# A change to a kernel

A Trainium2 kernel in raw Bass. Each change is traced through the code before it is run; then its result is given, and at the end why.

## The kernel

This version passes the check below. Parts that the changes do not touch are left out, as marked.

~~~python
from contextlib import ExitStack, contextmanager
import concourse.bass as bass
from concourse import mybir
from concourse.alu_op_type import AluOpType as ALU
ACT = mybir.ActivationFunctionType
AX = mybir.AxisListType.X
F32 = mybir.dt.float32
BF16 = mybir.dt.bfloat16
I32 = mybir.dt.int32
ds = bass.ds
P = 128
NB, SEQ, D = 32, 256, 128
TPB = SEQ // P
NT = NB * TPB
UT = 4
U = UT * P
# ... lines 17 to 19 left out
CB = INNER // P
# ... lines 21 to 24 left out
NH, HD = 16, 8
# ... lines 26 to 46 left out
OFF, NPACK = {}, 0
# ... lines 48 to 113 left out
def build(nc, x_in, pack_in, maskb_in, w0_in, w1_in, w3_in, out, ktab, ychan, q_stack, k_stack, ones_rows, v_ones,
          m_parts, xs1, xs3, ys):
    ctx = ExitStack()
    with ctx:
# ... lines 118 to 122 left out
        def sb(name, shape, dt=F32, stack=ctx):
            return stack.enter_context(nc.sbuf_tensor(name, shape, dt))
        def bank(name, stack, n=1):
# ... lines 126 to 234 left out
        attns = {t: dict(
            {k: sig(f"{t}_{k}", n) for k, n in (
                ("s1", units), ("mx", units), ("mf", 1), ("ms", 3), ("ml", 1), ("mt", 1), ("mc", 1), ("mout", 16), ("min", 16),
                ("vp", 2), ("s2", NH), ("ex", NH), ("pv", 4), ("ev", 2), ("tu", 2), ("rec", 2), ("on", 2), ("ot", 1),
# ... lines 239 to 250 left out
        def count(dve, src, first, n, *written):
            dve.wait_ge(*written)
            for t in range(n):
                dve.bn_stats(bn6[:, ds(first + t, 1), :], src[:, ds(first + t, 1), :])
# ... lines 255 to 290 left out
        def norm_tiles(dve, done, dst, src, first, n, r, ready_to_write, extra=None):
# ... lines 292 to 294 left out
            for t in range(n):
                ins = dve.tensor_scalar(dst[:, t, :], src[:, ds(first + t, 1), :].rearrange("p o d -> p (o d)"),
                                        mean[:, ds(first + t, 1)], r[:, ds(first + t, 1)], ALU.subtract, ALU.mult)
# ... lines 298 to 304 left out
        SI, SJ = 8, SEQ // 8
        QUAD = P // 4
        rows_of = ((2, xs1), (1, xs3))
        with ExitStack() as st:
# ... lines 309 to 311 left out
            far = sb("k_far", [P, P, SI], stack=st)
# ... lines 313 to 318 left out
            k_ones = sb("k_ones", [3 * NH, SEQ], BF16, stack=st)
# ... lines 320 to 324 left out
            with nc.Block() as block:
                c0 = n_chain[0]
                @block.vector
                def _(dve):
# ... lines 329 to 338 left out
                    rates = rate[:, :].unsqueeze(2)
                    dve.tensor_tensor(far[:, :, :], rates.to_broadcast([P, P, SI]),
                                      c("tvec").rearrange("p (i j) -> p i j", j=SJ)[:, :, 0].unsqueeze(1).to_broadcast([P, P, SI]),
                                      ALU.mult).then_inc(k_spaced, 1)
                    dve.tensor_tensor(near[:, :, :], rates.to_broadcast([P, P, SJ]),
                                      c("tvec", 0, SJ).unsqueeze(1).to_broadcast([P, P, SJ]), ALU.mult).then_inc(k_spaced, 1)
                    dve.wait_ge(k_decayed, 1)
                    dve.wait_ge(k_gained, 1)
                    dve.tensor_tensor(far[:, :, :], far[:, :, :], gain[:, :].unsqueeze(2).to_broadcast([P, P, SI]), ALU.mult
# ... lines 348 to 358 left out
                def _(pe):
# ... lines 360 to 366 left out
                    half = at_col[:, :, :, :].rearrange("p b (h q) j -> p (b h) (q j)", h=2)
                    for n in range(2 * CB):
                        pe.matmul(ps_k[:, n, :], at_row[:, :, :].rearrange("p g i -> p (g i)"), half[:, n, :],
# ... lines 370 to 372 left out
                    for q in range(QUAD):
                        for g in range(4):
                            for b in range(CB):
                                rows = slice(NSTATE * b, NSTATE * (b + 1))
                                n, col = 2 * b + q // (QUAD // 2), q % (QUAD // 2) * SJ
                                ins = pe.matmul(ps_k[QUAD * g:QUAD * g + SI, n, col:col + SJ], far[rows, 4 * q + g, :],
                                                near[rows, 4 * q + g, :], start=False, stop=True, skip_group_check=True)
                    ins.then_inc(k_summed, 1)
                @block.scalar
                def _(act):
# ... lines 383 to 385 left out
                    act.activation(far[:, :, :], far[:, :, :], ACT.Exp, scale=-1.0).then_inc(k_decayed, 1)
# ... lines 387 to 405 left out
                def _(sp):
# ... lines 407 to 413 left out
                    for g in range(4):
                        to = bass.AP(ktab.tensor, ktab.offset + g * (P + SEQ) + P, [[SJ, SI], [4 * (P + SEQ), CB * QUAD], [1, SJ]])
                        sp.dma_start(to, ksb[QUAD * g:QUAD * g + SI, :, :].rearrange("p n (q j) -> p (n q) j", j=SJ)
# ... lines 417 to 421 left out
        with ExitStack() as st_u:
# ... lines 423 to 507 left out
            with ExitStack() as st:
# ... lines 509 to 511 left out
                SLOTS = 4
# ... lines 513 to 581 left out
        with ExitStack() as st:
# ... lines 583 to 594 left out
            with pool.loop_block(NU) as block:
# ... lines 596 to 632 left out
                def _(gp):
                    def biased(n, j, r):
                        gp.wait_ge(*c_grown.now(n, 1))
                        xs = x_res[:, ds(n * UT, UT), :]
                        gp.tensor_tensor(xs, xs, every_row("outb").unsqueeze(1).to_broadcast([P, UT, D]), ALU.add
# ... lines 638 to 684 left out
        def route(tag, src, weights, bias, n_out, logits, h_all=None, affine=None, fetch=None):
            fr, lg, kept, aff, put = routes[tag]
            S = 3
            with ExitStack() as st:
# ... lines 689 to 692 left out
                with pool.loop_block(NU) as block:
# ... lines 694 to 702 left out
                    def _(dve):
                        def normed(n, j, r):
# ... lines 705 to 711 left out
                            dve.tensor_tensor(nrm[j][:, :, :], nrm[j][:, :, :],
                                              affine[0].unsqueeze(1).to_broadcast([P, UT, D]), ALU.mult).then_inc(aff.sem, 1)
                            dve.wait_ge(*aff.now(n, 2))
                            dve.tensor_tensor(nrm[j][:, :, :], nrm[j][:, :, :],
                                              affine[1].unsqueeze(1).to_broadcast([P, UT, D]), ALU.add
                                              ).then_inc(fr.nrm.sem, 1)
                        def keep(n, j, r):
                            dve.wait_ge(*lg.now(n, 1))
                            to, got = logits[:, ds(n * UT, UT), :], ps_l[:, j, 0:UT * n_out].rearrange("p (t e) -> p t e", t=UT)
                            if bias is None:
                                ins = dve.tensor_copy(to, got)
                            else:
                                ins = dve.tensor_tensor(to, got, bias.unsqueeze(1).to_broadcast([P, UT, n_out]), ALU.add)
# ... lines 725 to 749 left out
        def softmax_rows(dve, lg, out_e, m, s, n):
            link(dve, dve.tensor_reduce(m, lg, AX, ALU.max))
            link(dve, dve.tensor_tensor(out_e, lg, m.unsqueeze(2).to_broadcast([P, NT, n]), ALU.subtract))
# ... lines 753 to 758 left out
        with ExitStack() as st_d:
# ... lines 760 to 762 left out
            with ExitStack() as st:
                mx = sb("d_max", [P, NT], stack=st)
# ... lines 765 to 773 left out
                with nc.Block() as block:
                    k0, p0 = n_chain[0], n_pe[0]
                    @block.vector
                    def _(dve):
                        link(dve, dve.memset(zero[:, :], 0.0))
                        softmax_rows(dve, score[:, :, :], score[:, :, :], mx[:, :], rs[:, :], E0)
                        link(dve, dve.tensor_tensor(score[:, :, :], score[:, :, :],
                                                    rs[:, :].unsqueeze(2).to_broadcast([P, NT, E0]), ALU.mult))
# ... lines 782 to 800 left out
                        for g in range(NG):
                            half = ps_p[:, g // 2, (g % 2) * SEQ:(g % 2 + 1) * SEQ]
                            link(dve, dve.tensor_copy(pv[:, g], half.rearrange("p (h b e) -> p h b e", h=TPB, b=8)))
# ... lines 804 to 823 left out
            SLOTS = E0 * CAP
            with ExitStack() as st_x:
                xg = sb("xg", [P, E0, NB, CAP], stack=st_x)
                with ExitStack() as st:
# ... lines 828 to 831 left out
                    with pool.loop_block(NB // S) as block:
                        @block.vector
                        def _(dve):
                            with dve.Fori(0, NB // S) as i:
                                for j in range(S):
                                    norm_tiles(dve, g_n, nrm[j], x_res, (i * S + j) * TPB, TPB, rstd,
                                               g_mm.last(i, j + 1))
                                    for h in range(TPB):
                                        pl = place[:, ds((i * S + j) * TPB + h, 1), :].rearrange("p o e -> p (o e)")
                                        ins = dve.tensor_tensor(hot[j][:, h], pl.unsqueeze(2).to_broadcast([P, E0, CAP]),
                                                                c("iota").unsqueeze(1).to_broadcast([P, E0, CAP]),
# ... lines 843 to 880 left out
                        def at(i, n):
                            return xe[:, ds(i * (2 * NB * CAP) + n * 512, 512)]
# ... lines 883 to 940 left out
                with ExitStack() as st:
# ... lines 942 to 953 left out
                    with pool.loop_block(NB) as block:
                        @block.vector
                        def _(dve):
                            def normed(n, j, r):
                                norm_tiles(dve, fr_f.nrm, nrm, x_res, n * TPB, TPB, rstd, fr_f.tps.last(n, 1))
                            def weighted(n, j, r):
                                dve.wait_ge(*f_pt.last(n, 2))
                                for h in range(TPB):
                                    pl = place[:, ds(n * TPB + h, 1), :].rearrange("p o e -> p (o e)")
                                    dve.tensor_tensor(hot[:, h], pl.unsqueeze(2).to_broadcast([P, E0, CAP]),
                                                      c("iota").unsqueeze(1).to_broadcast([P, E0, CAP]),
                                                      ALU.is_equal).then_inc(f_h0.sem, 1)
                                for h in range(TPB):
                                    dve.wait_ge(*f_h0.now(n, h + 1))
                                    sc = score[:, ds(n * TPB + h, 1), :].rearrange("p o e -> p (o e)")
                                    dve.tensor_tensor(hot[:, h], hot[:, h], sc.unsqueeze(2).to_broadcast([P, E0, CAP]),
# ... lines 970 to 1192 left out
        def sorted_experts(tag, sel, weight, src, xs, w, w_in, f_dim, func, normed=None):
# ... lines 1194 to 1201 left out
            with ExitStack() as st:
# ... lines 1203 to 1207 left out
                with ExitStack() as sta:
# ... lines 1209 to 1220 left out
                    with nc.Block() as block:
# ... lines 1222 to 1227 left out
                        def _(dve):
# ... lines 1229 to 1240 left out
                            link(dve, dve.tensor_tensor(step_of[:, :, :],
                                                        cum[:, :, NT - 1].unsqueeze(2).to_broadcast([P, n_exp, NT]),
                                                        edge[:, :].unsqueeze(1).to_broadcast([P, n_exp, NT]), ALU.is_gt))
# ... lines 1244 to 1251 left out
                            link(dve, dve.tensor_tensor(loc[:, :, :], loc[:, :, :],
                                                        base[:, :].unsqueeze(1).to_broadcast([P, NT, n_exp]), ALU.add))
# ... lines 1254 to 1261 left out
                            link(dve, dve.tensor_tensor(past[:, :, :],
                                                        c("tvec", 0, n_tiles).unsqueeze(2).to_broadcast([P, n_tiles, n_exp - 1]),
                                                        tend[:, 0:n_exp - 1].unsqueeze(1).to_broadcast([P, n_tiles, n_exp - 1]),
# ... lines 1265 to 1404 left out
                with ExitStack() as ste:
# ... lines 1406 to 1431 left out
                    with pool.loop_block(n_tiles) as block:
# ... lines 1433 to 1446 left out
                        def _(dve):
# ... lines 1448 to 1454 left out
                            def step(n, j, r, ahead, now, behind):
# ... lines 1456 to 1459 left out
                                if ahead and j % 4 == 3:
                                    m, rm = next_of(j, r, 1)
                                    g = m // 4
                                    to = xt[:, 4 * g:4 * g + 4, D + 1]
                                    for half in (2 * g, 2 * g + 1):
                                        dve.wait_ge(*e_load[half].now(rm, 16))
                                    dve.wait_ge(*e_key.now(rm, g - 1))
                                    dve.scalar_tensor_tensor(empty[g][:, :], to, float(spare),
# ... lines 1468 to 1472 left out
                                    dve.tensor_tensor(key[g][:, :], empty[g][:, :], to, ALU.add).then_inc(e_key.sem, 1)
# ... lines 1474 to 1537 left out
        def collect(tag, choices, acc):
            loads, adds = collects[tag]
            S = len(loads)
            with ExitStack() as st:
                CT = 2 * UT
                steps = NT // CT // S
                got = [sb(f"{tag}_got{j}", [P, choices, CT, D], stack=st) for j in range(S)]
                of_choice = [ys[k * NB * SEQ:(k + 1) * NB * SEQ, :].rearrange("(p t) d -> p t d", p=P) for k in range(choices)]
                with pool.loop_block(steps) as block:
                    @block.sync
                    def _(sp):
                        with sp.Fori(0, steps) as i:
                            for j in range(S):
                                sp.wait_ge(*adds[j].last(i, choices))
                                for k in range(choices):
                                    sp.dma_start(got[j][:, k], of_choice[k][:, ds((i * S + j) * CT, CT), :]
                                                 ).then_inc(loads[j].sem, 16)
                    @block.vector
                    def _(dve):
                        with dve.Fori(0, steps) as i:
                            for k in range(choices):
                                for j in range(S):
# ... lines 1560 to 1563 left out
                                    dve.tensor_tensor(xs_u, xs_u, got[j][:, k], ALU.add).then_inc(adds[j].sem, 1)
                            for j in range(S):
                                count(dve, acc, (i * S + j) * CT, CT, *adds[j].now(i, choices))
        def pick(dve, sel, lg, m, w3, n):
            link(dve, dve.tensor_reduce(m, lg, AX, ALU.max))
            link(dve, dve.tensor_tensor(sel, lg, m.unsqueeze(2).to_broadcast([P, NT, n]), ALU.is_equal))
            rank = c("rank", 0, n).unsqueeze(1).to_broadcast([P, NT, n])
            link(dve, dve.tensor_tensor(sel, sel, rank, ALU.mult))
            link(dve, dve.tensor_reduce(w3, sel, AX, ALU.max))
            link(dve, dve.tensor_tensor(sel, sel, w3.unsqueeze(2).to_broadcast([P, NT, n]), ALU.is_equal))
        def over_tiles(v, n):
            return v.unsqueeze(2).to_broadcast([P, NT, n])
        stats(x_res)
        with ExitStack() as st1:
            h_all = sb("h_all1", [P, NT * P], stack=st1)
            s1, s2 = (sb(f"m1_sel{j}", [P, NT, E1], stack=st1) for j in range(2))
# ... lines 1580 to 1583 left out
            with ExitStack() as st:
                t1 = sb("m1_t", [P, NT], stack=st)
                with nc.Block() as block:
                    k0 = n_chain[0]
                    @block.vector
                    def _(dve):
                        pick(dve, s1[:, :, :], lg[:, :, :], m1[:, :], t1[:, :], E1)
                        link(dve, dve.scalar_tensor_tensor(lg[:, :, :], s1[:, :, :], -BIG, lg[:, :, :], ALU.mult, ALU.add))
# ... lines 1592 to 1602 left out
            sorted_experts("e1", (s1[:, :, :], s2[:, :, :]), (m1[:, :], m2[:, :]), x_res, xs1, w, w1_in, F1, ACT.Gelu,
# ... lines 1604 to 1607 left out
        SLOTS = 4
        VW = HD + 1
        def project(tag, src, w, buffers, load, keep=None, clear=False):
            fr, s = projections[tag]
            with ExitStack() as st:
# ... lines 1613 to 1618 left out
                v1 = [sb(f"{tag}_v{j}", [P, UT, NH, HD + 1], stack=st) for j in range(S)]
# ... lines 1620 to 1622 left out
                with pool.loop_block(NU) as block:
                    k_set = n_chain[0] + S
                    @block.vector
                    def _(dve):
# ... lines 1627 to 1642 left out
                        def split_on(n, j, r):
# ... lines 1644 to 1649 left out
                            to, got = v1[j][:, :, :, 0:HD], ps_v[:, 0, :].rearrange("p (t h e) -> p t h e", t=UT, h=NH)
                            if w["bv"] is None:
                                ins = dve.tensor_copy(to, got)
                            else:
                                bv = w["bv"].rearrange("p (h e) -> p h e", h=NH).unsqueeze(1).to_broadcast([P, UT, NH, HD])
                                ins = dve.tensor_tensor(to, got, bv, ALU.add)
                            ins.then_inc(s["vc"].sem, 1)
                        staggered(dve, NU, S, (0, normed), (2, split_on), (1, split))
                        if clear:
                            dve.wait_ge(loaded, 32)
                            link(dve, dve.tensor_copy(buffers["mskb"][:, :], buffers["msk"][:, :]))
                    if clear:
                        @block.gpsimd
                        def _(gp):
                            for u in range(SLOTS):
                                gp.memset(buffers["sk"][u][:, :, :], 0.0).then_inc(cleared, 1)
                                gp.memset(buffers["sq"][u][:, :, :], 0.0).then_inc(cleared, 1)
                    if keep is not None:
                        @block.gpsimd
                        def _(gp):
                            def kept(n, j, r):
                                gp.wait_ge(*fr.nrm.now(n, 1))
                                gp.tensor_tensor(keep[0][:, ds(n * UT, UT), :], nrm[j][:, :, :],
                                                 keep[1].unsqueeze(1).to_broadcast([P, UT, D]), ALU.add
# ... lines 1674 to 1712 left out
                    def _(sp):
                        sp.wait_ge(chained, k_set)
                        def store(n, j, r):
                            sp.wait_ge(*s["lo"].now(n, 2))
                            row = 0
                            for i in range(3):
                                to = [d.rearrange("h e a t -> (h e) a t")[:, row:row + 3 - i, ds(n * U, U)]
                                      for d in (q_stack, k_stack)]
                                sp.dma_start(to[0], parts[j][:, 0, 0:3 - i, :]).then_inc(s["stored"][j].sem, 16)
                                sp.dma_start(to[1], parts[j][:, 1, i:i + 1, :].to_broadcast([P, 3 - i, U])
# ... lines 1723 to 1726 left out
                                         v1[j][:, :, :, :].rearrange("p t h e -> p t (h e)")
                                         ).then_inc(s["v_stored"][j].sem, 16)
                        if clear:
                            sp.dma_start(buffers["msk"][:, :], maskb_in).then_inc(loaded, 16)
                        staggered(sp, NU, S, (0, store))
                        if clear:
                            sp.wait_ge(cleared, 2 * SLOTS)
                            for u in range(SLOTS):
                                sp.dma_start(buffers["sk"][u][KR:KM, :, :], ones_rows).then_inc(ones_in, 16)
                        for j in range(SLOTS * SEQ // U):
                            sp.wait_ge(*s["stored"][j].now(0, PARTS))
                            sp.wait_ge(*s["v_stored"][j].now(0, 16))
                        for u in range(SLOTS):
                            load(sp, u, u, first_in[tag.replace("p", "h")][u])
                        for j in range(S):
                            last = len(range(j, NU, S)) - 1
                            sp.wait_ge(*s["stored"][j].now(last, PARTS))
                            sp.wait_ge(*s["v_stored"][j].now(last, 16))
        HG = 4
        GROUPS = NH // HG
        BLOCKS = GROUPS // 2
        def attend(tag, causal, dst, w, buffers, load):
            s = attns[tag]
            scale = HD ** -0.5
            SW = SEQ + P if causal else TPB * SEQ
            UNITS = s["mx"].per
            def at(name, b, k):
                return s[name].now(b, k)
            def head(h):
                g, j = h // HG, h % HG
                return 8 * (g // 2) + 2 * j + g % 2
            with ExitStack() as st:
                sq, sk, mskb = (buffers[n] for n in ("sq", "sk", "mskb"))
                vb = [sb(f"{tag}_vb{u}", [P, TPB, NH, VW], stack=st) for u in range(SLOTS)]
                vp = [sb(f"{tag}_vp{n}", [P, TPB, NH, 32], stack=st) for n in range(2)]
                nm = [sb(f"{tag}_nm{n}", [P, NH, TPB], stack=st) for n in range(2)]
                mpart = sb(f"{tag}_mpart", [P, TPB, 3, NH], BF16, stack=st)
                mrest = sb(f"{tag}_mrest", [P, TPB, NH], stack=st)
                mT = sb(f"{tag}_mT", [3 * NH, SEQ], BF16, stack=st)
                pt = [sb(f"{tag}_pt{n}", [P, HG, SW], stack=st) for n in range(2)]
                sums = [sb(f"{tag}_sums{n}", [P, SEQ], stack=st) for n in range(BLOCKS)]
                rec = sb(f"{tag}_rec", [P, TPB, 8], stack=st)
                on = sb(f"{tag}_on", [P, TPB, NH, HD], stack=st)
# ... lines 1770 to 1777 stand in the diff
                ps_mf = bank(f"{tag}_ps_m", st)
                ps_o, ps_m = ps_of[:, 0, 0:SEQ], ps_mf[:, 0, 0:SEQ]
                def run(eng, step):
                    for b in range(-2, 1):
                        step(b, b % SLOTS, b // SLOTS, first=True, turn=b >= -1, body=b >= 0, tail=False)
                    with eng.Fori(0, (NB - 4) // SLOTS) as i:
                        for v in range(1, SLOTS + 1):
                            step(i * SLOTS + v, v % SLOTS, i + v // SLOTS, first=True, turn=True, body=True, tail=True)
                    for b in range(NB - 3, NB + 1):
                        step(b, b % SLOTS, b // SLOTS, first=b + 2 < NB, turn=b + 1 < NB, body=b < NB, tail=True)
                def ahead(u, r, n):
                    return (u + n) % SLOTS, r + (u + n) // SLOTS
                with pool.loop_block(NB) as block:
                    k_set = n_chain[0] + 4
                    @block.sync
                    def _(sp):
                        def load_values(b, u, up):
                            sp.dma_start(vb[u][:, :, :, :].rearrange("p t h e -> p t (h e)"),
                                         v_ones[ds(b * TPB, TPB)].rearrange("t p w -> p t w")).then_inc(up, 16)
                        def step(b, u, r, first, turn, body, tail):
                            if first and tail and not (isinstance(b, int) and b + 3 >= NB):
                                sp.wait_ge(*at("pv", b, 0))
                                slot = ahead(u, r, 3)[0]
                                load(sp, b + 3, slot, s["loaded"][slot].sem)
                                load_values(b + 3, slot, s["loaded"][slot].sem)
                            if turn:
                                sp.wait_ge(*at("mc", b + 1, 1))
                                sp.wait_ge(*at("min", b + 1, 0))
                                sp.dma_start(m_parts.rearrange("a h t -> (a h) t"), mT[:, :]).then_inc(s["mout"].sem, 16)
                                sp.wait_ge(*at("mout", b + 1, 16))
                                sp.dma_start(sq[ahead(u, r, 1)[0]][KR:KM, :, :], m_parts).then_inc(s["min"].sem, 16)
                        for b in range(SLOTS):
                            load_values(b, b, first_v[tag])
                        run(sp, step)
                    @block.vector
                    def _(dve):
                        for n in range(2):
                            link(dve, dve.memset(vp[n][:, :, :, :], 0.0))
                        link(dve, dve.memset(zero[:, :], 0.0))
                        link(dve, dve.tensor_copy(identb[:, :], ident))
                        def maximum(b, u, k):
                            n = u % 2
                            dve.wait_ge(*at("s1", b, k + 1))
                            if k == 0:
                                dve.wait_ge(*at("ml", b, -1))
                            pair = ps_1[:, 2 * (k % 2):2 * (k % 2) + 2, :]
                            if not causal:
# ... lines 1825 to 1835 stand in the diff
                            dve.wait_ge(*at("tu", b, k + 1))
                            dve.wait_ge(*at("on", b, k))
                            dve.reciprocal(rec[:, :, :], tv[:, :, :, HD]).then_inc(s["rec"].sem, 1)
                            dve.wait_ge(*at("rec", b, k + 1))
                            if k == 0:
                                dve.wait_ge(*at("ot", b, 0))
                            dve.tensor_tensor(on[:, :, 8 * k:8 * (k + 1), :], tv[:, :, :, 0:HD],
                                              rec[:, :, :].unsqueeze(3).to_broadcast([P, TPB, 8, HD]), ALU.mult
                                              ).then_inc(s["on"].sem, 1)
                        def added(b):
                            dve.wait_ge(*at("out", b, 1))
                            xd = dst[:, ds(b * TPB, TPB), :]
                            dve.tensor_tensor(xd, xd, ps_m.rearrange("p (t d) -> p t d", t=TPB), ALU.add
# ... lines 1849 to 1855 stand in the diff
                                if k == UNITS - 1 and tail:
# ... lines 1857 to 1866 stand in the diff
                    @block.gpsimd
                    def _(gp):
                        gp.wait_ge(chained, k_set)
# ... lines 1870 to 1876 stand in the diff
                            gp.tensor_tensor(mrest[:, :, :], neg, mpart[:, :, 0, :], ALU.subtract).then_inc(done.sem, 1)
                            gp.wait_ge(*at("ms", b, 2))
                            gp.tensor_tensor(mpart[:, :, 1, :], mrest[:, :, :], none, ALU.add).then_inc(done.sem, 1)
                            gp.wait_ge(*at("ms", b, 3))
                            gp.tensor_tensor(mpart[:, :, 2, :], mrest[:, :, :], mpart[:, :, 1, :], ALU.subtract
                                             ).then_inc(s["ml"].sem, 1)
                        def spread_values(b, u, r):
                            n = u % 2
                            if isinstance(b, int) and b < SLOTS:
                                gp.wait_ge(first_v[tag], 16 * SLOTS)
                            else:
                                gp.wait_ge(*s["loaded"][u].last(r, 64))
                            for half in range(2):
                                heads = slice(half, NH, 2)
                                gp.tensor_tensor(vp[n][:, :, heads, 16 * half:16 * half + VW], vb[u][:, :, heads, :],
                                                 zero[:, 0:1].unsqueeze(2).unsqueeze(3).to_broadcast([P, TPB, NH // 2, VW]), ALU.add
                                                 ).then_inc(s["vp"].sem, 1)
                        def step(b, u, r, first, turn, body, tail):
                            if turn:
                                nxt = ahead(u, r, 1)
                                split_max(b + 1, nxt[0] % 2)
                                if tail:
                                    gp.wait_ge(*at("pv", b, 0))
                                spread_values(b + 1, *nxt)
                        run(gp, step)
                    @block.tensor
                    def _(pe):
                        pe.wait_ge(chained, k_set)
                        pe.wait_ge(ones_in, 16 * SLOTS)
                        def unit_free(b, u, r, k):
                            if k == 0 and isinstance(b, int) and b < SLOTS:
                                pe.wait_ge(first_in[tag][u], 48)
                                if b == 2:
                                    pe.wait_ge(first_in[tag][3], 48)
                            elif k == 0:
                                pe.wait_ge(*s["loaded"][u].last(r, 64))
                            pe.wait_ge(*at("mx", b, k - 1))
                        def pair_scores(b, u, r, k):
                            unit_free(b, u, r, k)
                            for h in (2 * k, 2 * k + 1):
                                for q in range(TPB):
# ... lines 1918 to 1964 stand in the diff
                                                    start=True, stop=True)
                            ins.then_inc(s["s2"].sem, 1)
                        def weigh(b, u, g):
                            pe.wait_ge(*at("ex", b, HG * (g + 1)))
                            if g % 2 == 0:
                                pe.wait_ge(*at("ev", b, g // 2))
                            if g == 0:
                                pe.wait_ge(*at("vp", b, 2))
                            for t in range(TPB):
                                q0 = t * P if causal else 0
                                for j in range(HG):
                                    ins = pe.matmul(ps_o[32 * j:32 * (j + 1), q0:], vp[u % 2][:, t, head(HG * g + j), :],
                                                    pt[g % 2][:, j, t * SEQ:(t + 1) * SEQ - q0],
                                                    start=(g % 2 == 0 and t == 0), stop=(g % 2 == 1 and t == TPB - 1),
                                                    skip_group_check=True)
                            ins.then_inc(s["pv"].sem, 1)
                        def turn_sums(b, k):
                            pe.wait_ge(*at("ev", b, k + 1))
                            for q in range(TPB):
                                ins = pe.transpose(ps_m[:, q * P:(q + 1) * P], sums[k][:, q * P:(q + 1) * P], ident)
                            ins.then_inc(s["tu"].sem, 1)
                        def turn_max(b):
                            pe.wait_ge(*at("ml", b, 1))
                            for q in range(TPB):
                                ins = pe.matmul(ps_m[0:3 * NH, q * P:(q + 1) * P],
                                                mpart[:, q, :, :].rearrange("p a h -> p (a h)"), identb[:, :], start=True, stop=True)
                            ins.then_inc(s["mt"].sem, 1)
                        def turn_out(b):
                            pe.wait_ge(*at("on", b, BLOCKS))
                            for q in range(TPB):
                                ins = pe.transpose(ps_m[:, q * P:(q + 1) * P],
                                                   on[:, q, :, :].rearrange("p h e -> p (h e)"), ident)
                            ins.then_inc(s["ot"].sem, 1)
                        def project_out(b):
                            pe.wait_ge(*at("otc", b, 1))
                            for t in range(TPB):
                                ins = pe.matmul(ps_m[:, t * D:(t + 1) * D], oT[:, t * P:(t + 1) * P], w["o"], start=True, stop=True)
                            ins.then_inc(s["out"].sem, 1)
                        def step(b, u, r, first, turn, body, tail):
                            later = ahead(u, r, 2)
                            for h in range(NH):
                                g, j = h // HG, h % HG
                                if body:
                                    scores(b, u, h)
                                if j == 2:
                                    if g and body:
# ... lines 2011 to 2017 stand in the diff
                                if h == 5 and turn:
                                    if tail:
                                        pe.wait_ge(*at("on", b - 1, 1))
# ... lines 2021 to 2032 stand in the diff
                        run(pe, step)
                    @block.scalar
                    def _(act):
                        def weights(b, h):
                            g, j = h // HG, h % HG
                            act.wait_ge(*at("s2", b, h + 1))
                            if j == 0:
                                act.wait_ge(*at("pv", b, g - 1))
                            act.activation(pt[g % 2][:, j, :], ps_2[:, h % 2, 0:SW], ACT.Exp, scale=scale).then_inc(s["ex"].sem, 1)
                        def keep_sums(b, k):
                            act.wait_ge(*at("pv", b, 2 * k + 2))
                            act.wait_ge(*at("tu", b, k - 1))
                            act.activation(sums[k][:, :], ps_o, ACT.Copy).then_inc(s["ev"].sem, 1)
                        def step(b, u, r, first, turn, body, tail):
                            for h in range(NH):
                                if body:
                                    weights(b, h)
                                if h == 3 and tail:
                                    keep_sums(b - 1, 1)
                                if h == 5 and turn:
                                    act.wait_ge(*at("mt", b + 1, 1))
                                    act.wait_ge(*at("mout", b + 1, 0))
                                    act.activation(mT[:, :], ps_m[0:3 * NH, :], ACT.Copy).then_inc(s["mc"].sem, 1)
                                if h == 11 and body:
                                    keep_sums(b, 0)
                                if h == 12 and tail:
                                    act.wait_ge(*at("ot", b - 1, 1))
                                    act.wait_ge(*at("out", b - 1, 0))
                                    act.activation(oT[:, :], ps_m, ACT.Copy).then_inc(s["otc"].sem, 1)
                        run(act, step)
        stats(x_res)
        heads_in = dict(
            sq=[sb(f"h_sq{u}", [P, NH, SEQ], BF16) for u in range(SLOTS)],
            sk=[sb(f"h_sk{u}", [P, NH, SEQ], BF16) for u in range(SLOTS)])
        stm = ExitStack()
        heads_in["msk"] = sb("h_msk", [P, 3 * P], stack=stm)
        heads_in["mskb"] = sb("h_mskb", [P, 3 * P], BF16, stack=stm)
        def load_heads(sp, b, u, up):
            cols = ds(b * SEQ, SEQ)
            sp.dma_start(heads_in["sq"][u][0:KR, :, :], q_stack.rearrange("h e a t -> (e a) h t")[:, :, cols]).then_inc(up, 16)
            sp.dma_start(heads_in["sk"][u][0:KR, :, :], k_stack.rearrange("h e a t -> (e a) h t")[:, :, cols]).then_inc(up, 16)
            sp.dma_start(heads_in["sq"][u][KR:KM, :, :], heads_in["sk"][0][64:64 + KM - KR, :, :]).then_inc(up, 16)
        with ExitStack() as st2:
            w_qkv = sb("w_qkv2", [P, 3, D], stack=st2)
            with ExitStack() as st:
                w_turned = sb("w_turned2", [64, D], stack=st)
                ps_w = bank("w_ps2", st, 4)
                with nc.Block() as block:
                    k0, p0 = n_chain[0], n_pe[0]
                    @block.tensor
                    def _(pe):
# ... lines 2084 to 2086 left out
                        for n, name in ((1, "wuk"), (2, "wuv")):
                            first = OFF[name][0]
                            ins = pe.matmul(ps_w[:, 1 + n, 0:D], w_turned[32:64, :], pack[32:64, first:first + D],
# ... lines 2090 to 2103 left out
        with ExitStack() as st2:
# ... lines 2105 to 2108 left out
            with ExitStack() as st:
                s1, s2, ex = (sb(f"m2_sel{j}", [P, NT, E2], stack=st) for j in range(3))
                m1, m2, t1 = (sb(f"m2_t{j}", [P, NT], stack=st) for j in range(3))
                with nc.Block() as block:
                    k0 = n_chain[0]
                    @block.vector
                    def _(dve):
# ... lines 2116 to 2118 left out
                        pick(dve, s1[:, :, :], lg[:, :, :], m1[:, :], t1[:, :], E2)
                        link(dve, dve.scalar_tensor_tensor(lg[:, :, :], s1[:, :, :], -BIG, lg[:, :, :], ALU.mult, ALU.add))
                        pick(dve, s2[:, :, :], lg[:, :, :], m2[:, :], t1[:, :], E2)
                        link(dve, dve.tensor_tensor(s1[:, :, :], s1[:, :, :], s2[:, :, :], ALU.add))
                        link(dve, dve.tensor_tensor(s1[:, :, :], s1[:, :, :], ex[:, :, :], ALU.mult))
                        link(dve, dve.tensor_reduce(t1[:, :], s1[:, :, :], AX, ALU.add))
                        link(dve, dve.tensor_scalar(t1[:, :], t1[:, :], 1e-6, None, ALU.add))
                        link(dve, dve.reciprocal(t1[:, :], t1[:, :]))
                        link(dve, dve.tensor_tensor(comb[:, :, 0:E2], s1[:, :, :], over_tiles(t1[:, :], E2), ALU.mult))
# ... lines 2128 to 2131 left out
            with ExitStack() as st:
# ... lines 2133 to 2139 left out
                with pool.loop_block(NU) as block:
                    k_set = n_chain[0] + S
                    @block.vector
                    def _(dve):
                        for j in range(S):
                            link(dve, dve.memset(hw[j][:, :, :], 1.0))
                        def combined(n, j, r):
                            dve.wait_ge(*m_h.now(n, 1))
                            dve.wait_ge(*m_tr.ago(n, 1, S))
                            for t in range(UT):
                                cw = comb[:, ds(n * UT + t, 1), :].rearrange("p o e -> p (o e)")
                                ins = dve.tensor_tensor(
                                    hw[j][:, t, 0:RA].rearrange("p (e r) -> p e r", r=R2),
                                    ps_a[:, j, t * P:t * P + RA].rearrange("p (e r) -> p e r", r=R2),
                                    cw.unsqueeze(2).to_broadcast([P, E2 + 1, R2]), ALU.mult)
# ... lines 2155 to 2199 left out
        with ExitStack() as st:
# ... lines 2201 to 2211 left out
            with pool.loop_block(NU) as block:
# ... lines 2213 to 2245 left out
                def _(gp):
                    def biased(n, j, r):
                        gp.wait_ge(*fr_s.nrm.now(n, 1))
                        xs = x_res[:, ds(n * UT, UT), :]
                        gp.tensor_tensor(xs, xs, every_row("bout3").unsqueeze(1).to_broadcast([P, UT, D]), ALU.add
# ... lines 2251 to 2285 left out
        with ExitStack() as st3:
# ... lines 2287 to 2332 left out
            with ExitStack() as st:
# ... lines 2334 to 2337 left out
                with pool.loop_block(NU) as block:
                    k_sink = n_chain[0] + 1
                    @block.gpsimd
                    def _(gp):
                        def shift(n, j, r):
                            xs = x_res[:, ds(n * UT, UT), :]
                            gp.tensor_tensor(xs, xs, c("b2").unsqueeze(1).to_broadcast([P, UT, D]), ALU.add).then_inc(z_s.sem, 1)
                        staggered(gp, NU, S, (0, shift))
                    @block.vector
                    def _(dve):
                        link(dve, dve.scalar_tensor_tensor(sink[:, :], mean[:, :], -1.0, rstd[:, :], ALU.mult, ALU.mult))
                        def finish(n, j, r):
                            dve.wait_ge(*z_n.now(n, 1))
                            dve.tensor_tensor(fin[j][:, :, :], fin[j][:, :, :], c("g2").unsqueeze(1).to_broadcast([P, UT, D]),
# ... lines 2352 to 2377 left out
def kernel(**inputs):
# ... lines 2379 to 2470 left out
    ktab = nc.dram_tensor("ktab", (INNER, P + SEQ), F32).ap()
    ychan = nc.dram_tensor("ychan", (INNER, NB, SEQ), F32).ap()
    q_stack, k_stack = (nc.dram_tensor(n, (NH, HD, 6, NB * SEQ), BF16).ap() for n in ("q_stack", "k_stack"))
    ones_rows = nc.dram_tensor("ones_rows", (3, NH, SEQ), BF16).ap()
    v_ones = nc.dram_tensor("v_ones", (NT, P, NH * (HD + 1)), F32).ap()
    m_parts = nc.dram_tensor("m_parts", (3, NH, SEQ), BF16).ap()
# ... lines 2477 to 2481 left out
~~~

## The check

Each version is built for the chip and then run in the instruction-level simulator with its race detector on. The run must end, and the outputs must be finite and agree with the reference within bounds. A version can fail by a data race, a semaphore race, a deadlock, NaN or inf, wrong values, a read of memory that it has not written, or a refusal by the build. The simulator fills memory that was never written with NaN and refuses most reads of bytes that still belong to an earlier tile.

## Change 1, to the kernel above

~~~diff
--- before.py
+++ after.py
@@ -1770,8 +1770,6 @@
                 oT = sb(f"{tag}_oT", [P, SEQ], stack=st)
                 identb = sb(f"{tag}_identb", [P, P], BF16, stack=st)
                 zero = sb(f"{tag}_zero", [P, 1], stack=st)
-                if causal:
-                    far = [sb(f"{tag}_far{n}", [P, NH], stack=st) for n in range(2)]
                 ps_1 = bank(f"{tag}_ps_1", st, 4)
                 ps_2 = bank(f"{tag}_ps_2", st, 2)
                 ps_of = bank(f"{tag}_ps_o", st)
@@ -1825,11 +1823,11 @@
                                 to, got = nm[n][:, 2 * k:2 * k + 2, :], pair.rearrange("p o (q c) -> p o q c", q=TPB)
                             elif k % 3 != 1:
                                 h0 = 8 * (k // 3) + HG * (k % 3 // 2)
-                                to = nm[n][:, h0:h0 + HG, :].rearrange("p h q -> p q h")
-                                got = pair.rearrange("p o (h c) -> p o h c", h=HG)
+                                to = nm[n][:, h0:h0 + HG, 1].rearrange("p (o h) -> p o h", o=2)
+                                got = pair.rearrange("p o (h c) -> p o h c", c=SEQ)
                             else:
-                                to = far[n][:, 8 * (k // 3):8 * (k // 3) + 8].rearrange("p (o h) -> p o h", o=2)
-                                got = pair.rearrange("p o (h c) -> p o h c", h=HG)
+                                to = nm[n][:, 8 * (k // 3):8 * (k // 3) + 8, 0].rearrange("p (o h) -> p o h", o=2)
+                                got = pair.rearrange("p o (h c) -> p o h c", c=P)
                             dve.tensor_reduce(to, got, AX, ALU.max, negate=True).then_inc(s["mx"].sem, 1)
                         def norm(b, k):
                             tv = ps_m.rearrange("p (q h e) -> p q h e", q=TPB, e=16)
@@ -1849,7 +1847,7 @@
                                               ).then_inc(s["x"].sem, 1)
                         def step(b, u, r, first, turn, body, tail):
                             for k in range(UNITS):
-                                if k == (0 if causal else 1) and tail:
+                                if k == 1 and tail:
                                     norm(b - 1, 0)
                                 if k == (3 if causal else 4) and tail:
                                     norm(b - 1, 1)
@@ -1857,10 +1855,6 @@
                                     added(b - 1)
                                 if first:
                                     maximum(b + 2, u, k)
-                            if first and causal:
-                                dve.wait_ge(*at("mx", b + 2, UNITS))
-                                dve.tensor_tensor(nm[u % 2][:, :, 1], nm[u % 2][:, :, 1], far[u % 2][:, :], ALU.min
-                                                  ).then_inc(s["mf"].sem, 1)
                             if tail:
                                 count(dve, dst, (b - 1) * TPB, TPB, *at("x", b - 1, 1))
                         run(dve, step)
@@ -1870,7 +1864,7 @@
                         def split_max(b, n):
                             neg, done = nm[n][:, :, :].rearrange("p h q -> p q h"), s["ms"]
                             none = zero[:, 0:1].unsqueeze(2).to_broadcast([P, TPB, NH])
-                            gp.wait_ge(*(at("mf", b, 1) if causal else at("mx", b, UNITS)))
+                            gp.wait_ge(*at("mx", b, UNITS))
                             gp.wait_ge(*at("mt", b, 0))
                             gp.tensor_tensor(mpart[:, :, 0, :], neg, none, ALU.add).then_inc(done.sem, 1)
                             gp.wait_ge(*at("ms", b, 1))
@@ -1918,47 +1912,56 @@
                                     ins = pe.matmul(ps_1[:, h % 4, q * SEQ:(q + 1) * SEQ], sq[u][:, h, q * P:(q + 1) * P],
                                                     sk[u][:, h, :], start=True, stop=True)
                             ins.then_inc(s["s1"].sem, 1)
-                        def near_scores(b, u, r, half, part, q):
+                        def late_scores(b, u, r, half, part, bank):
                             k = 3 * half + 2 * part
-                            if q == 0:
+                            if bank == 0:
                                 unit_free(b, u, r, k)
+                            o = ps_1[:, 2 * (k % 2) + bank, :].rearrange("p (h c) -> p h c", c=SEQ)
+                            for j in range(2):
+                                h = 8 * half + HG * part + 2 * bank + j
+                                pe.matmul(o[:, j, :], sq[u][:, h, P:2 * P], sk[u][:, h, :], start=True, stop=False,
+                                          skip_group_check=True)
+                            ins = pe.matmul(o[:, :, P:2 * P], mskb[:, 0:P], mskb[:, P:2 * P].unsqueeze(1).to_broadcast([P, 2, P]),
+                                            start=False, stop=True, skip_group_check=True)
+                            if bank == 1:
+                                ins.then_inc(s["s1"].sem, 1)
+                        def early_scores(b, u, r, half, bank):
+                            k = 3 * half + 1
+                            if bank == 0:
+                                unit_free(b, u, r, k)
+                            o = ps_1[:, 2 * (k % 2) + bank, :].rearrange("p (h c) -> p h c", c=P)
                             for j in range(HG):
-                                h = 8 * half + HG * part + j
-                                o = ps_1[:, 2 * (k % 2) + q, j * P:(j + 1) * P]
-                                pe.matmul(o, sq[u][:, h, q * P:(q + 1) * P], sk[u][:, h, q * P:(q + 1) * P], start=True, stop=False)
-                                ins = pe.matmul(o, mskb[:, 0:P], mskb[:, P:2 * P], start=False, stop=True)
-                            if q == TPB - 1:
+                                h = 8 * half + HG * bank + j
+                                pe.matmul(o[:, j, :], sq[u][:, h, 0:P], sk[u][:, h, 0:P], start=True, stop=False,
+                                          skip_group_check=True)
+                            ins = pe.matmul(o[:, :, :], mskb[:, 0:P], mskb[:, P:2 * P].unsqueeze(1).to_broadcast([P, HG, P]),
+                                            start=False, stop=True, skip_group_check=True)
+                            if bank == 1:
                                 ins.then_inc(s["s1"].sem, 1)
-                        def far_scores(b, u, r, half):
-                            k = 3 * half + 1
-                            unit_free(b, u, r, k)
-                            for j in range(8):
-                                h = 8 * half + j
-                                ins = pe.matmul(ps_1[:, 2 * (k % 2) + j // HG, j % HG * P:(j % HG + 1) * P],
-                                                sq[u][:, h, P:2 * P], sk[u][:, h, 0:P], start=True, stop=True)
-                            ins.then_inc(s["s1"].sem, 1)
                         def max_scores(b, u, r, h):
                             if not causal:
                                 if h % HG == 0 or h % HG == HG - 1:
                                     pair_scores(b, u, r, 2 * (h // HG) + (h % HG) // 3)
                                 return
                             half, i = h // 8, h % 8
-                            if i == 0 or i == 3:
-                                near_scores(b, u, r, half, 0, i // 3)
-                            if i == 4:
-                                far_scores(b, u, r, half)
+                            if i == 0 or i == 1:
+                                late_scores(b, u, r, half, 0, i)
+                            if i == 3 or i == 4:
+                                early_scores(b, u, r, half, i - 3)
                             if i == 5 or i == 7:
-                                near_scores(b, u, r, half, 1, (i - 5) // 2)
+                                late_scores(b, u, r, half, 1, (i - 5) // 2)
                         def scores(b, u, h):
                             if h == 0:
                                 pe.wait_ge(*at("min", b, 16))
                             pe.wait_ge(*at("ex", b, h - 1))
                             o, hd = ps_2[:, h % 2, :], head(h)
                             if causal:
-                                pe.matmul(o[:, 0:SEQ], sk[u][:, hd, 0:P], sq[u][:, hd, :], start=True, stop=False)
-                                pe.matmul(o[:, 0:P], mskb[:, 0:P], mskb[:, 2 * P:3 * P], start=False, stop=True)
-                                pe.matmul(o[:, SEQ:SW], sk[u][:, hd, P:2 * P], sq[u][:, hd, P:], start=True, stop=False)
-                                ins = pe.matmul(o[:, SEQ:SW], mskb[:, 0:P], mskb[:, 2 * P:3 * P], start=False, stop=True)
+                                pe.matmul(o[:, 0:SEQ], sk[u][:, hd, 0:P], sq[u][:, hd, :], start=True, stop=False, skip_group_check=True)
+                                pe.matmul(o[:, SEQ:SW], sk[u][:, hd, P:2 * P], sq[u][:, hd, P:], start=True, stop=False,
+                                          skip_group_check=True)
+                                ins = pe.matmul(o.rearrange("p (t q) -> p t q", q=SEQ)[:, :, 0:P], mskb[:, 0:P],
+                                                mskb[:, 2 * P:3 * P].unsqueeze(1).to_broadcast([P, 2, P]),
+                                                start=False, stop=True, skip_group_check=True)
                             else:
                                 for t in range(TPB):
                                     ins = pe.matmul(o[:, t * SEQ:(t + 1) * SEQ], sk[u][:, hd, t * P:(t + 1) * P], sq[u][:, hd, :],
@@ -2011,7 +2014,7 @@
                                         weigh(b, u, g - 1)
                                     if not g and tail:
                                         weigh(b - 1, (u - 1) % SLOTS, GROUPS - 1)
-                                if h == 1 and tail:
+                                if h == 2 and tail:
                                     if not (isinstance(b, int) and b < 2):
                                         pe.wait_ge(*at("x", b - 2, 1))
                                     turn_sums(b - 1, 0)
@@ -2021,12 +2024,12 @@
                                     elif body:
                                         pe.wait_ge(*at("mc", b, 1))
                                     turn_max(b + 1)
-                                if h == 7 and tail:
+                                if h == 8 and tail:
                                     pe.wait_ge(*(at("mc", b + 1, 1) if turn else at("on", b - 1, 1)))
                                     turn_sums(b - 1, 1)
                                 if h == 11 and tail:
                                     turn_out(b - 1)
-                                if h == 13 and tail:
+                                if h == 14 and tail:
                                     project_out(b - 1)
                                 if first:
                                     max_scores(b + 2, *later, h)
~~~

### Trace

1. Hunks in order.
 - Setup: `far` (two SBUF tiles `[P, NH]`) goes.
 - DVE `maximum`: results go straight into `nm[n][..., 1]` (late queries) and `nm[n][..., 0]` (early queries), with new views of the `ps_1` pair.
 - DVE `step`: `norm(b - 1, 0)` moves from k=0 to k=1 for causal, and the `ALU.min` fold with its `mf` increment goes.
 - GpSimd `split_max`: waits on `mx` at UNITS instead of `mf`.
 - PE: `near_scores`/`far_scores` become `late_scores`/`early_scores`, writing `ps_1` with one mask matmul per bank. `scores` writes `ps_2` with one mask matmul for both blocks.
 - PE `step`: `turn_sums` moves to h=2 and h=8, `project_out` to h=14.

2. Removed tile and fold. `far` was written by `maximum` and read by the fold, and both uses go. The fold's wait on `mx` and its `mf` increment go with it. The only printed waiter on `mf` was `split_max`, which now waits `at("mx", b, UNITS)`. The signal is still declared with nobody using it, which blocks nothing. The line `gp.wait_ge(*at("mx", b, UNITS))` closes this.

3. Coverage of `nm`. UNITS is 6. Units k=0,2,3,5 give h0 = 0, 4, 8, 12, four heads each into q=1. Units k=1 and 4 give heads 0-7 and 8-15 into q=0. All 32 entries are written before `mx` reaches 6. The overwrite of an old slot is guarded by `dve.wait_ge(*at("ml", b, -1))` at k=0, which is kept.

4. Shapes. `pair` is `[P, 2, 512]`. With c=256 it becomes `[P, 2, 2, 256]`, reduced to 2x2 values, and `to` is `[P, 2, 2]`. With c=128 it becomes `[P, 2, 4, 128]`, and `to` is `[P, 2, 4]`. Head order agrees: late head = h0 + 2*bank + j, early head = 8*half + 4*bank + j. The mask matmul covers 2x128 or 4x128 columns, at most 512 and inside one bank. In `scores`, `o` has 512 columns, so the view with q=256 gives two runs, columns 0-127 and 256-383. The mask source repeats by broadcast on the moving side, a read. Shapes agree.

5. Does the new schedule lock up?
 - PE issues late unit 0 at h=0 and 1, so `s1` rises at h=1. DVE does `maximum` k=0, then `norm(b-1,0)` waits for `tu` 1, which PE raises at h=2. PE needs only `ev` and an older `x` there.
 - Early unit 1 at h=3,4 waits for `mx` 0, and late unit 2 at h=5,7 waits for `mx` 1; DVE already raised that before norm.
 - At h=5, `turn_max` waits for `on` 1, which norm 0 gives.
 - DVE at k=3 waits for `tu` 2 from h=8. From DVE's `maximum` in this step, PE needs only those earlier units to reach h=8. Unit 3 at h=8,9 needs `mx` 2.
 - Unit 4 at h=11,12 needs `mx` 3. Unit 5 at h=13,15 needs `mx` 4, raised by `maximum` k=3 after norm 1.
 - `added` comes before `maximum` 5 and needs `out` from h=14. That needs `otc`, which ACT gives at its h=12 after `ot` from h=11.
 - First trip b=-2 has no tail, and last trip b=NB has only tail, so these waits follow the same order. No cycle appears.

6. Bank reuse in `ps_1`. Unit k uses banks 2*(k%2) and the next. `at("mx", b, k - 1)` says unit k-2 has been reduced, which is the last user of that pair. For k=0 this is unit 4 of the batch before. Reads and writes of a bank stay ordered.

7. Do the new accumulation groups keep their partial sums? Take `scores`, causal, h=0, bank 0 of `ps_2`:
 - `pe.matmul(o[:, 0:SEQ], ..., start=True, ...)` clears the bank's bits, writes columns 0-255 and sets their bits.
 - `pe.matmul(o[:, SEQ:SW], ..., start=True, ...)` writes columns 256-383. By the Trainium skill's PSUM page, a first matmul clears the written-bits over the whole 2 KiB bank in the quadrants it writes, not only over its own columns. Both outputs cover all 128 partitions, so the bits of columns 0-255 become clear while their data stays. Bits are set again only for 256-383.
 - The mask matmul has `start=False` and writes columns 0-127 and 256-383. On 256-383 the bit is set, so it adds. On 0-127 the bit is clear, so it overwrites.
 Could ordering on PE rescue this? No: the skill says matmuls start and complete in program order, and that order is exactly the harmful one.

8. The old code, for contrast, issued the mask matmul for columns 0-127 before the second `start=True`. The clear then fell on a finished group, whose data stays. The new order opens the second group while the first still awaits its mask. `skip_group_check=True` on these calls asks for a check to be skipped, and it changes no bit. A refusal on that ground is therefore not indicated by the printed lines.

9. Same test on `late_scores`, bank 0, part 0, half 0: head 0 starts at columns 0-255, then head 1 starts at 256-511 and clears head 0's bits. The mask matmul on columns 128-255 overwrites head 0's diagonal scores and adds for head 1. In `early_scores`, four starts leave bits set only for j=3, so heads j=0,1,2 hold nothing but mask. Their maxima become those of the mask product. This damages the shift used for the softmax; a consistent shift alone would mostly cancel.

10. Damage from step 7 does not cancel. In `ps_2`, the block of keys 0-127 by queries 0-127 holds only the mask product, for every head and batch of the causal pass. ACT then computes `ACT.Exp` of it into `pt`. Both the query-key product and the shift rows are gone there. Assuming the usual mask (zero for allowed, large negative for forbidden; its contents are in lines left out), queries 0-127 get equal weights on allowed keys. These queries have no other keys, since t=1 starts at `q0 = P`. Their attention output becomes a plain mean of values, far from the reference.

11. NaN or inf instead? In the early block the exponentials are near 1 or 0 and the row sum is positive, since each query may see itself. For late queries the shift may miss a diagonal maximum, but earlier-key scores still enter it, and an overflow would need very large scores. `reciprocal` then takes a positive sum. Finite and wrong is the expected result.

12. Weighing. Semaphores, banks and shapes close in steps 2 to 6. The certain fault on every schedule is the second `start=True` in one bank before the first group's mask matmul, in `scores` above all, with the same fault in `late_scores` and `early_scores`. The forecast is that the run ends, with finite outputs that miss the reference. The remaining doubt is small, and concerns only whether the simulator clears bits over the whole bank as the chip does.

Verdict before the run: it gives wrong values (chance of passing: 8 in 100).

### Result

The version produced NaN or inf.

~~~text
NonfiniteError: dt.float32@h2_ps_2_set:[[1024, 128], [1, 384]]_acted has 8 nonfinite elements, 0.016276041666666664%
~~~

## Trying a fix

Step 7, with step 9 for `ps_1`, found this fault. In `h2_ps_2`, 384 is `SW`; 8 of 128 x 384 is the printed percentage. Likely infinities in columns 256-383, whose shift missed diagonal scores. Each bank needs one `start=True`, on its first matmul.

~~~diff
--- before.py
+++ after.py
@@ -1920,5 +1920,5 @@
                             for j in range(2):
                                 h = 8 * half + HG * part + 2 * bank + j
-                                pe.matmul(o[:, j, :], sq[u][:, h, P:2 * P], sk[u][:, h, :], start=True, stop=False,
+                                pe.matmul(o[:, j, :], sq[u][:, h, P:2 * P], sk[u][:, h, :], start=(j == 0), stop=False,
                                           skip_group_check=True)
                             ins = pe.matmul(o[:, :, P:2 * P], mskb[:, 0:P], mskb[:, P:2 * P].unsqueeze(1).to_broadcast([P, 2, P]),
@@ -1933,5 +1933,5 @@
                             for j in range(HG):
                                 h = 8 * half + HG * bank + j
-                                pe.matmul(o[:, j, :], sq[u][:, h, 0:P], sk[u][:, h, 0:P], start=True, stop=False,
+                                pe.matmul(o[:, j, :], sq[u][:, h, 0:P], sk[u][:, h, 0:P], start=(j == 0), stop=False,
                                           skip_group_check=True)
                             ins = pe.matmul(o[:, :, :], mskb[:, 0:P], mskb[:, P:2 * P].unsqueeze(1).to_broadcast([P, HG, P]),
@@ -1958,5 +1958,5 @@
                             if causal:
                                 pe.matmul(o[:, 0:SEQ], sk[u][:, hd, 0:P], sq[u][:, hd, :], start=True, stop=False, skip_group_check=True)
-                                pe.matmul(o[:, SEQ:SW], sk[u][:, hd, P:2 * P], sq[u][:, hd, P:], start=True, stop=False,
+                                pe.matmul(o[:, SEQ:SW], sk[u][:, hd, P:2 * P], sq[u][:, hd, P:], start=False, stop=False,
                                           skip_group_check=True)
                                 ins = pe.matmul(o.rearrange("p (t q) -> p t q", q=SEQ)[:, :, 0:P], mskb[:, 0:P],
~~~

The first matmul clears the whole bank's bits on all four quadrants. Later products find their own disjoint columns clear and overwrite stale data, then the shared mask matmul finds every bit set and adds. The old maxima and scores return. No wait, count or size changes. The remaining risk is a schedule or value fault hidden behind the infinities, which steps 2 to 6 make unlikely. Chance of passing: 90 in 100.

The patched version passed the check.

The pass confirms that one `start=True` per bank cures the fault: later outputs overwrite disjoint columns, and the shared mask matmul adds. No wait is added and nothing of the change is given up. The three hunks ran together, so none is proven alone, and the run does not confirm that the infinities lay in columns 256-383. The patched version was not run on a chip.

## Why change 1 failed

The rule is on the Trainium skill's PSUM page: `first_mm` clears a bank's written-bits in its quadrants, and a later matmul without it overwrites where they are clear. Before the change, each mask matmul closed its group before the next `start=True` in that bank, and `far_scores` added nothing afterwards. By the same page a chip would lose the sums too, with no error; whether it also overflows there was not run.

The trace in hindsight. Steps 7 and 9 hold, but step 11 turned them into the wrong class. It said "an overflow would need very large scores" and assumed, without a bound, that earlier-key scores keep the shift close enough. Step 9 had likewise said "a consistent shift alone would mostly cancel". That holds only while `ACT.Exp` stays in range. Step 12 carried the finite forecast on, and its stated doubt, only whether the simulator clears the whole bank, left out an overflow.

The printed code shows the mismatch. In `late_scores` the maximum of each even head loses its scores against keys 128-255, while `scores` still gives columns 256-383 the full product. The exponent there is no longer bounded from above. With `scale` at 8 ** -0.5, fp32 overflows once a score exceeds its shift by about 251. The size of the inputs is not printed, but the lost bound is.

The wrong values of step 10, in columns 0-127, follow from the code as well, but the nonfinite elements stopped the run. The patched version has neither that fault nor those of step 9.

To carry over. When several groups on disjoint columns of one PSUM bank, in the same quadrants, are opened before a shared accumulating matmul, allow only the first a `start=True`. Groups in different quadrants of a bank do not clear each other's bits. If the damaged scores feed a softmax maximum, check whether the exponent is still bounded from above before forecasting finite values.
